# A change to a kernel

A Trainium2 kernel in raw Bass. Each change is traced through the code before it is run; then its result is given, and at the end why.

## The inputs

From the reference program:

~~~python
kernel_name = 'mk_flamingo_gated_d4_seqx_r8_1d4021'
~~~

The reference program's inputs, by name, type and shape:

~~~text
x: float32 [8, 256, 128]
ctx_1024: float32 [8, 256, 128]
mask_BxS2_if0: int32 [8, 256]
g_xattn: float32 [4]
g_ffn: float32 [4]
L0_ffn_ew: float32 [6, 3]
L0_ffn_act_w: float32 [6]
L0_ffn_We: float32 [20, 128, 128]
L0_ffn_be: float32 [20, 128]
L0_ffn_Wq: float32 [6, 128, 128]
L0_ffn_Wk: float32 [6, 128, 128]
L0_ffn_Wv: float32 [6, 128, 128]
L0_ffn_Wo: float32 [6, 128, 128]
L0_ffn_ln_g: float32 [128]
L0_ffn_ln_b: float32 [128]
L1_xattn_ln_gamma: float32 [128]
L1_xattn_ln_beta: float32 [128]
L1_xattn_w_q: float32 [128, 1024]
L1_xattn_w_kv: float32 [128, 2048]
L1_xattn_w_out: float32 [1024, 128]
L1_xattn_b_out: float32 [128]
L1_xattn_gate: float32 [1]
L1_ffn_clip_x: float32 [1]
L1_ffn_clip_down: float32 [1]
L1_ffn_w_gate: float32 [352, 128]
L1_ffn_w_up: float32 [352, 128]
L1_ffn_w_down: float32 [128, 352]
L2_xattn_W: float32 [128, 128]
L2_xattn_b: float32 [128]
L2_ffn_w1: float32 [512, 128]
L2_ffn_b1: float32 [512]
L2_ffn_w2: float32 [128, 512]
L2_ffn_b2: float32 [128]
L3_xattn_Wq: float32 [128, 128]
L3_xattn_bq: float32 [128]
L3_xattn_Wk: float32 [128, 128]
L3_xattn_bk: float32 [128]
L3_xattn_Wv: float32 [128, 128]
L3_xattn_bv: float32 [128]
L3_xattn_Wo: float32 [128, 128]
L3_xattn_bo: float32 [128]
L3_ffn_r1_w: float32 [64, 134]
L3_ffn_r1_b: float32 [64]
L3_ffn_r2_w: float32 [32, 64]
L3_ffn_w_up: float32 [32, 512, 128]
L3_ffn_w_down: float32 [32, 128, 256]
L3_ffn_a_up: float32 [16, 256, 128]
L3_ffn_a_down: float32 [16, 128, 128]
~~~

## The kernel

This version passes the check below. Parts that the changes do not touch are left out, as marked.

~~~python
from contextlib import ExitStack
import numpy as np
import concourse.bass as bass
from concourse import mybir
from concourse.alu_op_type import AluOpType as ALU
F32 = mybir.dt.float32
BF16 = mybir.dt.bfloat16
F32R = mybir.dt.float32r
U32 = mybir.dt.uint32
I32 = mybir.dt.int32
ACT = mybir.ActivationFunctionType
AX = mybir.AxisListType.X
RMAX = bass.bass_isa.ReduceOp.max
ds = bass.ds
P = 128
B, S, D = 8, 256, 128
NT = B * S // P
# ... lines 18 to 21 left out
class Flow:
# ... lines 23 to 34 left out
    def own(self, sem):
        n = self.name
        self.parts_in, self.kept = sem(n + "_parts_in"), sem(n + "_kept")
        self.stk_full, self.stk_hi, self.stk_done = sem(n + "_stk_full"), sem(n + "_stk_hi"), sem(n + "_stk_done")
        self.nmax_full, self.nmax_out = sem(n + "_nmax_full"), sem(n + "_nmax_out")
        self.top_in = [sem(n + "_top_in_first"), sem(n + "_top_in_second")]
        self.slots_in = [sem(f"{n}_slots_in_{k}") for k in range(self.ring)]
# ... lines 42 to 106 left out
def flamingo(nc, T, out):
    with ExitStack() as ctx:
        def sb(name, shape, dt=F32, scope=ctx):
            return scope.enter_context(nc.sbuf_tensor(name, shape, dt))
        sems = {}
        def sem(name):
            if name not in sems:
                sems[name] = ctx.enter_context(nc.semaphore(name))
            return sems[name]
        banks = ctx.enter_context(nc.psum_tensor("bank", [P, 8, 512], F32))
        bank = [banks[:, i, :] for i in range(8)]
        bank16 = [b.bitcast(BF16) for b in bank]
        ident = sb("ident", [P, P])
# ... lines 120 to 128 left out
        V = sb("V", [P, NT * 16 * 32])
# ... lines 130 to 163 left out
        stage_done = sem("stage_done")
        dma_in = sem("dma_in")
        dma_out = sem("dma_out")
        full = {"A": sem("full_act"), "D": sem("full_dve")}
        evac = {"A": sem("evac_act"), "D": sem("evac_dve")}
        ln_ask, ln_answer = sem("ln_ask"), sem("ln_answer")
        dve_chain, act_chain, pool_chain = sem("dve_chain"), sem("act_chain"), sem("pool_chain")
        sm_full, max_done = sem("sm_full"), sem("max_done")
        for L in attentions:
            L.own(sem)
        st_full, exp_done, pv_done, norm_done = sem("st_full"), sem("exp_done"), sem("pv_done"), sem("norm_done")
        ot_free, rt_full = sem("ot_free"), sem("rt_full")
        mean_ask, mean_full = sem("mean_ask"), sem("mean_full")
        class Seat:
# ... lines 178 to 187 left out
            def link(self, ins):
                self.links += 1
                ins.then_inc(self.chain, 1)
                self.eng.wait_ge(self.chain, self.links)
            def barrier(self):
                self.barriers += 1
                self.eng.drain().then_inc(stage_done, 1)
                self.eng.wait_ge(stage_done, 5 * self.barriers)
            def settle(self):
                for who in "AD":
                    if self.emptied[who]:
                        self.eng.wait_ge(evac[who], self.emptied[who])
            def follow(self):
                for who in "AD":
                    past = [c for w, c in self.uses[:-3] if w == who]
                    if past:
                        self.eng.wait_ge(evac[who], past[-1])
# ... lines 205 to 209 left out
            def fill(self, who):
                j = self.next_bank(who)
                if j >= 8:
                    w, c = self.uses[j - 8]
                    self.eng.wait_ge(evac[w], c)
                return j % 8
            def take(self, who, me):
                j = self.next_bank(who)
                if who != me:
                    return None
                self.eng.wait_ge(full[me], self.emptied[me])
                return j % 8
        def rstd_dve(v, var, n, eps, scale):
# ... lines 223 to 225 left out
            d.drain().then_inc(ln_ask, 1)
# ... lines 227 to 236 left out
        def bc(ap, shape):
            return ap.to_broadcast(shape)
# ... lines 239 to 265 left out
        t_full, t_done, u_full, u_done = sem("t_full"), sem("t_done"), sem("u_full"), sem("u_done")
        y_full, y_done = sem("y_full"), sem("y_done")
        wd_in, w_full, w_hi, w_done = sem("wd_in"), sem("w_full"), sem("w_hi"), sem("w_done")
# ... lines 269 to 299 left out
        def flow_pool(g, L, base):
            e = g.eng
            for kind, u, j in L.events():
# ... lines 303 to 320 left out
                elif kind == "S" and L.node:
# ... lines 322 to 326 left out
                    for k in range(2):
# ... lines 328 to 331 left out
                        e.tensor_tensor(lo, node, hi.bitcast(F32), ALU.subtract).then_inc(L.parts_in, 1)
        def flow_pe(p, L, base):
# ... lines 334 to 357 left out
            def mask_a(g):
                if g > Pb + 1:
                    pe.wait_ge(max_done, g - 1)
                for t in range(2):
                    o = t * S + t * P
                    for x in range(2):
                        pe.matmul(bank[L.first(g - Pb) + x][:, o:o + P], identb[:, :], cmask[:, 0, :], start=(t == 0), stop=False,
                                  skip_group_check=True)
            for kind, u, j in L.events():
# ... lines 367 to 369 left out
                if kind == "W":
                    b = turning(kind, u, j)
                    pe.wait_ge(wd_in, 2 * u + 2)
                    for k in range(3):
                        e_ = NODES[u][k][0]
                        w = wd[:, k, :] if k < 2 else Wn[:, 2, u, :]
                        pe.matmul(b[:, k * P:(k + 1) * P], WeT[:, e_, :], w, start=True, stop=True,
                                  skip_group_check=True)
                        last = pe.matmul(b[:, 3 * P + k:3 * P + k + 1], w, beT[:, e_:e_ + 1], start=True, stop=True,
                                         skip_group_check=True)
# ... lines 380 to 489 left out
        def flow_act(a, L, base):
            act = a.eng
            Pb, Ub = base["P"], base["U"]
            place = L.banks()
            for kind, u, j in L.events():
# ... lines 495 to 503 left out
                elif kind == "O":
                    act.wait_ge(pv_done, (Pb + L.pairs * u) // 2 + 2 * (j + 1))
                    act.copy(OT[:].rearrange("p k q -> p (k q)"), bank[4]).then_inc(ot_free, 1)
# ... lines 507 to 540 left out
        def flow_dve(v, L, base):
            d = v.eng
            Pb, Ub = base["P"], base["U"]
            place = L.banks()
            for kind, u, j in L.events():
                g = Pb + L.pairs * u + j
                c, n = u // B, u % B
                if kind == "A":
# ... lines 549 to 551 left out
                    A = banks[:, L.first(j):L.first(j) + 2, :]
# ... lines 553 to 576 left out
                elif kind == "R":
# ... lines 578 to 586 left out
                    d.tensor_tensor(y.rearrange("p t (x d) -> p t x d", d=L.dh), o[:, :, :, 0:L.dh],
                                    bc(R, [P, 2, 8, L.dh]), ALU.mult).then_inc(norm_done, 1)
                elif kind == "W":
# ... lines 590 to 593 left out
                    for k in range(2):
                        d.scalar_tensor_tensor(out=wst[:, par, k, 1, :], in0=b[:, k * P:(k + 1) * P], scalar=e_[k],
                                               in1=wst[:, par, k, 0, :].bitcast(F32), op0=ALU.mult,
                                               op1=ALU.subtract)
# ... lines 598 to 603 left out
        def setup_sp(s):
            e = s.eng
            e.dma_start(X[:], x_rows).then_inc(dma_in, 16)
            e.dma_start(ident[:], T["c_ident"]).then_inc(dma_in, 16)
            e.dma_start(cmaskf[:], T["c_mask"].rearrange("a p k -> p a k")).then_inc(dma_in, 16)
            e.dma_start(bmean[:], T["c_bmean"]).then_inc(dma_in, 16)
            e.dma_start(gates[:, 0:4], T["g_xattn"].rearrange("(a n) -> a n", a=1).to_broadcast([P, 4])).then_inc(dma_in, 16)
            e.dma_start(gates[:, 4:8], T["g_ffn"].rearrange("(a n) -> a n", a=1).to_broadcast([P, 4])).then_inc(dma_in, 16)
# ... lines 612 to 617 left out
        def setup_dve(v):
            v.eng.wait_ge(dma_in, 16 * v.count("in", N_IN))
            v.link(v.eng.tensor_copy(identb[:], ident[:]))
# ... lines 621 to 628 left out
        def rotate(seat, src, dst, tmp):
            e = seat.eng
            for j in range(2):
# ... lines 632 to 635 left out
                c = bc(rope[:, 0, j, :].unsqueeze(1).unsqueeze(1), sh)
                s = bc(rope[:, 1, j, :].unsqueeze(1).unsqueeze(1), sh)
# ... lines 638 to 641 left out
                e.tensor_tensor(ye, t1, t2, ALU.subtract)
# ... lines 643 to 675 left out
        def l0x_dve(v):
# ... lines 677 to 684 left out
            v.link(d.tensor_tensor(xc, xs, bc(bank[0][:, 0:256].unsqueeze(2), sh), ALU.subtract))
# ... lines 686 to 690 left out
            v.link(d.tensor_tensor(xc, xc, bc(st3[:].unsqueeze(2), sh), ALU.mult))
# ... lines 692 to 715 left out
        def transposes_pe(p, src, who="ADAD"):
            for c, w in enumerate(who):
                p.follow()
                b = p.fill(w)
                for k in range(4):
                    last = p.eng.transpose(bank[b][:, k * P:(k + 1) * P], src(4 * c + k), ident[:, :])
                last.then_inc(full[w], 1)
        def cols_pe(p, weight, srcT, who="ADAD"):
            for c, w in enumerate(who):
                p.follow()
                b = p.fill(w)
                p.eng.matmul(bank[b][0:weight.shape[1], :], weight, srcT[:, c * 512:(c + 1) * 512],
                             start=True, stop=True).then_inc(full[w], 1)
        def rows_pe(p, srcT, weight, who="ADAD"):
            for c, w in enumerate(who):
                p.follow()
                b = p.fill(w)
                for k in range(4):
                    t = 4 * c + k
                    last = p.eng.matmul(bank[b][:, k * P:(k + 1) * P], srcT[:, t * P:(t + 1) * P], weight,
                                        start=True, stop=True, skip_group_check=True)
                last.then_inc(full[w], 1)
        def empty(seat, me, put, who="ADAD"):
            for c, w in enumerate(who):
                b = seat.take(w, me)
                if b is not None:
                    put(c, bank[b][:, :]).then_inc(evac[me], 1)
        def put_plain(seat, me, dst):
            def put(c, b):
                o = dst[:, c * 512:(c + 1) * 512]
                return seat.eng.copy(o, b) if me == "A" else seat.eng.tensor_copy(o, b)
# ... lines 747 to 754 left out
        def put_v(seat, me, L):
            def put(c, b):
                o = v_view(L)[:, 4 * c:4 * c + 4, :, 0:L.dh].rearrange("p t h d -> p (t h) d")
                i = b.rearrange("p (x d) -> p x d", d=L.dh)
                return seat.eng.copy(o, i) if me == "A" else seat.eng.tensor_copy(o, i)
# ... lines 760 to 762 left out
        s1 = ExitStack()
        nodes = sb("nodes", [P, 6, B * S], scope=s1)
        WeT = sb("WeT", [P, 20, D], scope=s1)
        spare = V[:, NT * 8 * 32 + 24 * D:NT * 16 * 32].rearrange("p (a c) -> p a c", c=D)
        WeS, lng = spare[:, 0:6], spare[:, 6:8]
# ... lines 768 to 787 left out
        def row_bc(name, n):
            return T[name].rearrange("(a n) -> a n", a=1).to_broadcast([P, n])
        def l0f_sp(s):
            e = s.eng
            loads = [(WeT[:], T["L0_WeT"]),
# ... lines 793 to 797 left out
                     (ew[:], T["L0_ffn_ew"].rearrange("(a c) k -> a (c k)", a=1).to_broadcast([P, 18])),
# ... lines 799 to 810 left out
        def l0f_pool(g):
# ... lines 812 to 815 left out
            for c in range(6):
                e.tensor_tensor(WeS[:, c], WeS[:, c], bc(ew[:, 3 * c:3 * c + 1], [P, D]), ALU.mult)
                g.link(e.tensor_tensor(Wn[:, 3, c], Wn[:, 3, c], bc(actw[:, c:c + 1], [P, D]), ALU.mult))
# ... lines 819 to 823 left out
        def l0f_pe(p):
# ... lines 825 to 827 left out
            p.settle()
# ... lines 829 to 845 left out
        def l0f_dve(v):
# ... lines 847 to 861 left out
            v.link(d.tensor_tensor(Qf[:], Qf[:], bc(lng[:, 0].unsqueeze(1), sh_), ALU.mult))
            v.link(d.tensor_tensor(Qf[:], Qf[:], bc(lng[:, 1].unsqueeze(1), sh_), ALU.add))
# ... lines 864 to 868 left out
        s2 = ExitStack()
# ... lines 870 to 889 left out
        p_full, hi_done, lo_done = sem("p_full"), sem("hi_done"), sem("lo_done")
        vch_full, vch_free = sem("vch_full"), sem("vch_free")
        nm_in, nm_full, nm_free = sem("nm_in"), sem("nm_full"), sem("nm_free")
        l1_sm, l1_max, l1_st, l1_exp, l1_pv = sem("l1_sm"), sem("l1_max"), sem("l1_st"), sem("l1_exp"), sem("l1_pv")
        pair_done, key_sum = sem("pair_done"), sem("key_sum")
        eo_full, eo_copy, et_full, eo_free = sem("eo_full"), sem("eo_copy"), sem("et_full"), sem("eo_free")
        def order1():
            out = [("V", 0, 0), ("V", 0, 1), ("V", 1, 0), ("V", 1, 1)]
            for u in range(-1, UNITS):
                a, b = u + 1 < UNITS, u >= 0
                for j in range(4):
# ... lines 901 to 910 left out
                    if b and j >= 2:
                        out.append(("G", u, j - 2))
                    elif u >= 1 and j == 0:
                        out.append(("G", u - 1, 3))
                    if u >= 2 and u % 2 == 0 and j >= 2:
                        out.append(("E" if j == 2 else "T", u // 2 - 1, 0))
                if a:
                    out.append(("A", u + 1, 3))
                if b:
                    out += [("W", u, 3), ("G", u, 2)]
                if a:
                    out.append(("N", u + 1, 0))
            return out + [("G", UNITS - 1, 3), ("E", B - 1, 0), ("T", B - 1, 0)]
# ... lines 924 to 935 left out
        def l1x_pool(g):
            e = g.eng
            def eye(c):
                return bc(ident[:, c:c + 8].unsqueeze(2), [P, 8, P])
# ... lines 940 to 954 left out
        def l1x_pe(p):
# ... lines 956 to 959 left out
            p.settle()
            for kind, u, j in order1():
                g = 4 * u + j
                b, r = u // 2, u % 2
                if kind == "P":
                    if g > 0:
                        pe.wait_ge(lo_done, g)
                    w = slice(((4 * r) + j) * P, ((4 * r) + j + 1) * P)
                    pe.matmul(bank[5][:, 0:S], w_q[:, w], xnT[:, b * S:(b + 1) * S],
                              start=True, stop=True, skip_group_check=True)
                    pe.matmul(bank[5][:, S:2 * S], w_kv[:, w], ctxA[:, b * S:(b + 1) * S],
                              start=True, stop=True, skip_group_check=True).then_inc(p_full, 1)
# ... lines 972 to 981 left out
                elif kind == "A":
# ... lines 983 to 985 left out
                    for t in range(2):
                        for x in range(2):
                            y = qk_hi[64 * x:64 * x + 64, r, j]
                            last = pe.matmul(bank[x][:, t * S:(t + 1) * S], y[:, t * P:(t + 1) * P], y[:, S:2 * S],
                                             start=(t == 0), stop=True, skip_group_check=True)
# ... lines 991 to 999 left out
                elif kind == "B":
# ... lines 1001 to 1005 left out
                    for t in range(2):
                        k = slice(S + t * P, S + (t + 1) * P)
                        for f in range(4):
                            for x in range(2):
                                rs = slice(64 * x, 64 * x + 64)
# ... lines 1011 to 1013 left out
                                last = pe.matmul(bank[2 + x][:, t * S:(t + 1) * S], w, m, start=(t == 0 and f == 0),
                                                 stop=(f == 3), skip_group_check=True)
                    last.then_inc(l1_st, 1)
                elif kind == "W":
# ... lines 1018 to 1023 left out
                    for k in range(2):
                        for x in range(2):
                            pe.matmul(y[64 * x:64 * x + 64, 0:S], Vr[:, u % 8, k, 2 * j + x, :],
                                      Pp[:, g % 4, x, k * S:(k + 1) * S], start=(k == 0), stop=(k == 1),
                                      skip_group_check=True)
                    pe.wait_ge(key_sum, g + 1)
                    for x in range(2):
                        last = pe.matmul(y[64 * x:64 * x + 64, S:2 * S], ones[:, 0:64], Psum[:, g % 2, x, :],
                                         start=True, stop=True, skip_group_check=True)
                    last.then_inc(l1_pv, 1)
                elif kind == "E":
# ... lines 1035 to 1037 left out
                    for c in range(8):
                        last = pe.matmul(bank[6][:, 0:S], w_out[:, c, :], AnT[:, u % 2, c, :], start=(c == 0),
                                         stop=(c == 7), skip_group_check=True)
                    last.then_inc(eo_full, 1)
                elif kind == "T":
                    pe.wait_ge(eo_copy, u + 1)
                    for t in range(2):
                        last = pe.transpose(bank[6][:, S + t * P:S + (t + 1) * P], outT[:, t * P:(t + 1) * P],
                                            ident[:, :])
                    last.then_inc(et_full, 1)
            p.barrier()
        def l1x_act(a):
# ... lines 1050 to 1056 left out
            for kind, u, j in order1():
                g = 4 * u + j
                if kind == "P":
                    act.wait_ge(p_full, g + 1)
                    act.copy(qk_hi[:, u % 2, j, :], bank[5]).then_inc(hi_done, 1)
                elif kind == "V":
                    act.wait_ge(vch_full, 2 * u + j + 1)
                    act.copy(Vr[:, u % 8, j].rearrange("p h d -> p (h d)"), bank[6]).then_inc(vch_free, 1)
# ... lines 1065 to 1070 left out
                elif kind == "E":
                    act.wait_ge(eo_full, u + 1)
                    act.copy(outT[:], bank[6][:, 0:S]).then_inc(eo_copy, 1)
            a.barrier()
        def l1x_dve(v):
# ... lines 1076 to 1083 left out
            v.link(d.tensor_tensor(X[:], X[:], bc(brow[:].unsqueeze(1), [P, NT, D]), ALU.add))
            for kind, u, j in order1():
# ... lines 1086 to 1088 left out
                if kind == "P":
                    d.wait_ge(hi_done, g + 1)
                    d.tensor_tensor(qk_lo[:, r, j, :], bank[5], qk_hi[:, r, j, :].bitcast(F32),
                                    ALU.subtract).then_inc(lo_done, 1)
                elif kind == "A":
# ... lines 1094 to 1097 left out
                    if j == 3:
# ... lines 1099 to 1101 left out
                        top = bc(m.unsqueeze(2), [P, 2, 2, 8])
                        d.tensor_scalar(NMr[:, :, :, 0:8], top, -1.0, None, ALU.mult).then_inc(nm_in, 1)
                        d.wait_ge(nm_in, 3 * u + 1)
                        for x in range(2):
                            d.scalar_tensor_tensor(out=NMr[:, :, x, 8:16], in0=m, scalar=-1.0, in1=NMr[:, :, x, 0:8],
                                                   op0=ALU.mult, op1=ALU.subtract).then_inc(nm_in, 1)
# ... lines 1108 to 1110 left out
                elif kind == "G":
# ... lines 1112 to 1132 left out
        s3 = ExitStack()
# ... lines 1134 to 1156 left out
        all_ask, all_done = sem("all_ask"), sem("all_done")
# ... lines 1158 to 1183 left out
        def round_clip(v, src, dst, tmp, lo, hi):
            d = v.eng
            v.link(d.tensor_scalar(tmp, src, ROUND, ROUND, ALU.add, ALU.subtract))
# ... lines 1187 to 1195 left out
        def everywhere(v, k):
            v.eng.drain().then_inc(all_ask, 1)
            v.eng.wait_ge(all_done, v.count("all"))
        def ffn_dve(v, Q):
# ... lines 1200 to 1202 left out
            top = {"apply_absolute_value": Q.gated}
# ... lines 1204 to 1206 left out
            v.link(d.tensor_reduce(top1[:, 0:1], flat(Qf), AX, ALU.max, **top))
# ... lines 1208 to 1219 left out
            v.link(d.tensor_tensor(W, W, bc(Iw.unsqueeze(2), [fb, 4 * nw, D]), ALU.mult))
# ... lines 1221 to 1227 left out
            if not Q.gated:
                v.link(d.reciprocal(iw1[:, 0], sw1[:, 0]))
                v.link(d.tensor_tensor(b1c[:], b1c[:], iw1[:, 0], ALU.mult))
                v.link(d.tensor_scalar(b1c[:], b1c[:], ROUND, ROUND, ALU.add, ALU.subtract))
# ... lines 1232 to 1235 left out
            for c in range(4):
                for k in range(4):
                    i = 4 * c + k
                    o = hT[0:fb, k, c * 512:(c + 1) * 512]
                    v.take("A", "D")
                    if Q.gated:
                        b = v.take("D", "D")
                        d.wait_ge(evac["A"], v.emptied["A"])
                        d.scalar_tensor_tensor(out=o, in0=bank[b][0:fb, :], scalar=sw1[0:fb, 1, k:k + 1],
                                               in1=gact[0:fb, i % 2, :], op0=ALU.mult,
                                               op1=ALU.mult).then_inc(evac["D"], 1)
                        d.wait_ge(evac["D"], v.emptied["D"])
                    else:
                        d.wait_ge(evac["A"], v.emptied["A"])
                    last = d.tensor_reduce(most[0:fb, i:i + 1], o, AX, ALU.max, **top)
# ... lines 1251 to 1256 left out
            if not Q.gated:
                v.link(d.reciprocal(sw2[:, 1:2], sw2[:, 0:1]))
                v.link(d.tensor_tensor(b2c[:], b2c[:], sw2[:, 1:2], ALU.mult))
                v.link(d.tensor_scalar(b2c[:], b2c[:], ROUND, ROUND, ALU.add, ALU.subtract))
                v.link(d.tensor_tensor(b2c[:], b2c[:], sw2[:, 0:1], ALU.mult))
                v.link(d.tensor_scalar(diag[:, 1], ident[:], b2c[:, 0:1], g, ALU.mult, ALU.mult))
            v.link(d.tensor_scalar(diag[:, 0], ident[:], sw2[:, 0:1], g, ALU.mult, ALU.mult))
# ... lines 1264 to 1271 left out
            v.settle()
            if not Q.gated:
                v.link(d.tensor_tensor(X[:], X[:], bc(orow[:, 1].unsqueeze(1), [P, NT, D]), ALU.add))
            v.settle()
            def add_rows(c, b):
                t = O[:, 4 * c:4 * c + 4, :]
                v.link(d.tensor_tensor(t, b.rearrange("p (t c) -> p t c", c=D),
                                       bc(orow[:, 0].unsqueeze(1), [P, 4, D]), ALU.mult))
# ... lines 1280 to 1282 left out
        FFN_T = "ADAD"
        def ffn_put_t(seat, me, Q):
            fb = Q.fb
            cp = seat.eng.copy if me == "A" else seat.eng.tensor_copy
# ... lines 1287 to 1296 left out
        def ffn_pe(p, Q):
# ... lines 1298 to 1302 left out
            p.settle()
            for c, w in enumerate(FFN_T):
                b = bank16[p.fill(w)]
# ... lines 1306 to 1315 left out
                last.then_inc(full[w], 1)
            p.settle()
            for c in range(4):
                for k in range(4):
                    for i, w in enumerate("AD" if Q.gated else "A"):
                        b = bank[p.fill(w)]
                        pe.matmul(b[0:fb, :], w1T[:, i, k, 0:fb], xqT[:, c * 512:(c + 1) * 512],
                                  start=True, stop=True).then_inc(full[w], 1)
            p.barrier()
            p.settle()
            b = bank[p.fill("D")]
            for i in range(1 if Q.gated else 2):
                last = pe.matmul(b[:, i * P:(i + 1) * P], ones[:, :], diag[:, i], start=True, stop=True,
                                 skip_group_check=True)
            if Q.gated:
                last = pe.matmul(b[:, P:2 * P], ones[:, :], diag[:, 0], start=True, stop=True,
                                 skip_group_check=True)
            last.then_inc(full["D"], 1)
            for c in range(4):
                b = bank[p.fill("D")]
                for t in range(4):
                    for k in range(4):
                        last = pe.matmul(b[:, t * P:(t + 1) * P], hq[0:fb, k, (4 * c + t) * P:(4 * c + t + 1) * P],
                                         w2T[0:fb, k, :], start=(k == 0), stop=(k == 3), skip_group_check=True)
                last.then_inc(full["D"], 1)
            p.barrier()
        def ffn_act(a, Q):
# ... lines 1343 to 1351 left out
            a.settle()
            for c in range(4):
                for k in range(4):
                    i = 4 * c + k
                    b = a.take("A", "A")
                    if Q.gated:
                        if i >= 2:
                            act.wait_ge(evac["D"], a.emptied["D"] - 1)
                        act.activation(gact[0:fb, i % 2, :], bank[b][0:fb, :], ACT.Silu,
                                       scale=sw1[0:fb, 0, k:k + 1]).then_inc(evac["A"], 1)
                        a.take("D", "A")
                    else:
                        act.activation(hT[:, k, c * 512:(c + 1) * 512], bank[b][:, :], ACT.Relu,
                                       scale=sw1[:, 0, k:k + 1], bias=b1c[:, k:k + 1]).then_inc(evac["A"], 1)
            a.barrier()
            for _ in range(5):
                a.take("D", "A")
            a.barrier()
        def x_loads(k):
            if k == 2:
                return [(Kf[:], T["ctx_1024"].rearrange("b (t p) c -> p (b t) c", p=P)),
                        (wx[:, 3], T["L2_WT"]), (bx[:, 3], row_bc("L2_xattn_b", D)),
                        (padi[:], T["mask_BxS2_if0"].unsqueeze(0).to_broadcast([16, B, S])),
                        (L2.rowk[:], T["c_rows"])]
            return ([(ctxT[:], T["ctxT"])] + [(wx[:, i], T[f"L3_W{n}T"]) for i, n in enumerate("qkvo")]
                    + [(bx[:, i], row_bc(f"L3_xattn_b{n}", D)) for i, n in enumerate("qkvo")]
# ... lines 1378 to 1386 left out
        def x_pool(g, k):
            L = attentions[k]
            values_ones(g, L)
            if k == 3:
                g.eng.drain().then_inc(v_blank, 1)
            loaded(g, len(x_loads(k)))
            queries_blank(g, L)
            if k == 2:
                g.link(g.eng.tensor_copy(v_view(L)[:, :, :, 0:L.dh], Kf[:].rearrange("p t (h d) -> p t h d", d=L.dh)))
                g.link(g.eng.tensor_scalar(padr[:], padi[:], 1.0, MASKED, ALU.is_equal, ALU.mult))
# ... lines 1397 to 1428 left out
        ln_ready, v_blank = sem("ln_ready"), sem("v_blank")
        def x_dve(v, k):
# ... lines 1431 to 1434 left out
            if k == 3:
                d.drain().then_inc(ln_ready, 1)
                empty(v, "D", put_plain(v, "D", ocol))
                def biased(dst, i):
                    def put(c, b):
                        n = D // L.dh
                        if i == 2:
                            o = v_view(L)[:, 4 * c:4 * c + 4, :, 0:L.dh]
                            r = bx[:, i].rearrange("p (h d) -> p h d", d=L.dh).unsqueeze(1)
                            return d.tensor_tensor(o, b.rearrange("p (t h d) -> p t h d", t=4, d=L.dh),
                                                   bc(r, [P, 4, n, L.dh]), ALU.add)
                        return d.tensor_tensor(dst[:, 4 * c:4 * c + 4, :], b.rearrange("p (t c) -> p t c", t=4),
                                               bc(bx[:, i].unsqueeze(1), [P, 4, D]), ALU.add)
                    return put
                for i, dst in enumerate((Qf, Kf, V)):
# ... lines 1450 to 1454 left out
            v.link(d.tensor_tensor(X[:], X[:], bc(bx[:, 3].unsqueeze(1), [P, NT, D]), ALU.add))
# ... lines 1456 to 1465 left out
        E, G, CAP, HID = 32, 16, 80, 64
        assert CAP == int(1.25 * B * S / E)
        NTOK = B * S
        s5 = ExitStack()
        st = sb("st", [P, NT, 8], scope=s5)
        stT = sb("stT", [8, NTOK], scope=s5)
        xfT = sb("xfT", [P, NTOK], scope=s5)
        hr = Pt[0:HID, 0:4, :].rearrange("p i c -> p (i c)")
# ... lines 1474 to 1480 stand in the diff
        i8 = sb("i8", [P, NT, 8], U32, scope=s5)
        i2 = sb("i2", [P, 2, NT], scope=s5)
        col = sb("col", [P, 4, NT], scope=s5)
        XG = sb("XG", [P, NT, D + 2], scope=s5)
        vals = sb("vals", [E, 2, CAP], scope=s5)
        idx = sb("idx", [E, CAP], U32, scope=s5)
        slot = sb("slot", [CAP, 2, E], scope=s5)
        sloti = sb("sloti", [CAP, E], U32, scope=s5)
        RING = 8
        xg = sb("xg", [CAP, RING, D + 2], scope=s5)
        xeT = sb("xeT", [P, 2, CAP], scope=s5)
        sil = sb("sil", [P, 2, 3, CAP], scope=s5)
        he = sb("he", [P, 2, 3, CAP], scope=s5)
# ... lines 1494 to 1505 stand in the diff
        m_up_full, m_sil, m_h = sem("m_up_full"), sem("m_sil"), sem("m_h")
        m_y_full, m_rows = sem("m_y_full"), sem("m_rows")
        m_w = [sem(f"m_weights{i}") for i in range(NW)]
        m_g = [sem(f"m_gathered{i}") for i in range(RING)]
# ... lines 1510 to 1515 stand in the diff
            return V[:, 1920 * i:1920 * (i + 1)] if i < WV else Wg[:, i - WV, :]
# ... lines 1517 to 1523 stand in the diff
            for dst, src in moe_loads():
                e.dma_start(dst, src).then_inc(dma_in, 16)
            s.count("in", 6)
            for y in ("s_y_even", "s_y_odd"):
                e.dma_start(T[y][0:2 * NTOK].rearrange("(p r) c -> p (r c)", p=P),
                            T["c_zero"].to_broadcast([P, 2 * NTOK * D // P])).then_inc(m_zero, 16)
            for i in range(5):
                e.dma_start(weights(i), T["L3_experts"][i]).then_inc(m_w[i], 16)
# ... lines 1532 to 1546 stand in the diff
                for b, y in enumerate(("s_y_even", "s_y_odd")):
                    e.dma_start(Yl[:, 4 * c:4 * c + 4, b],
                                T[y][1024 * c:1024 * (c + 1)].rearrange("(t p a) c -> p t a c", p=P, a=2)
                                ).then_inc(m_fin[c], 16)
            for c in range(4):
                e.wait_ge(m_x, c + 1)
                e.dma_start(out.rearrange("b (t p) c -> p (b t) c", p=P)[:, 4 * c:4 * c + 4],
                            X[:, 4 * c:4 * c + 4]).then_inc(dma_out, 16)
            s.count("out", 4)
            s.barrier()
        def moe_pool(g):
            e = g.eng
            g.count("in", 6)
# ... lines 1560 to 1565 stand in the diff
            for k in range(RING):
                gather(k)
            for k in range(E):
                e.wait_ge(m_rows, 2 * k + 2)
                if k >= 2:
                    e.wait_ge(m_put[(k - 2) % 4], 16 * ((k - 2) // 4 + 1))
                e.indirect_dma_start(out=T["s_y_odd" if k % 2 else "s_y_even"],
                                     out_offset=bass.IndirectOffsetOnAxis(ap=dsti[:, k % 4:k % 4 + 1], axis=0),
                                     in_=ye[:, k % 4, :], in_offset=None).then_inc(m_put[k % 4], 16)
                if k + RING < E:
                    gather(k + RING)
            g.barrier()
        def moe_pe(p):
# ... lines 1579 to 1582 left out
            for c, w in enumerate("ADAD"):
                b = bank[p.fill(w)]
                for k in range(4):
                    last = pe.transpose(b[0:7, k * P:(k + 1) * P], st[:, 4 * c + k, 0:7], ident[:, :])
                last.then_inc(full[w], 1)
            p.settle()
            for c in range(4):
                b = bank[p.fill("A")]
                o = slice(c * 512, (c + 1) * 512)
                pe.matmul(b[0:HID, :], r1[:, :], xfT[:, o], start=True, stop=False)
                pe.matmul(b[0:HID, :], r1s[0:7, :], stT[0:7, o], start=False, stop=True).then_inc(full["A"], 1)
            p.settle()
            b = bank[p.fill("D")]
            for t in range(NT):
                last = pe.matmul(b[:, t * E:(t + 1) * E], hr[:, t * P:(t + 1) * P], r2[:, :], start=True,
# ... lines 1598 to 1608 stand in the diff
                last = pe.transpose(b[0:CAP, k * E:(k + 1) * E], vals[:, k, :], ident[0:E, 0:E])
            last.then_inc(full["D"], 1)
            for k in range(3):
                pe.matmul(bank[k], ident[:, :], xfT[:, 512 * k:512 * k + 512], start=True, stop=True)
            p.settle()
            p.barrier()
            def turn(e):
                pe.wait_ge(m_g[e % RING], 16 * (e // RING) + 16)
                if e >= 1:
                    pe.wait_ge(m_xt_free, e)
                pe.transpose(bank[4][:, 0:CAP], xg[:, e % RING, 0:D], ident[0:CAP, 0:CAP]).then_inc(m_xt_full, 1)
            def up(e):
                q, g = e % 2, e // 2
                w = weights(g)
                pe.wait_ge(m_w[g % NW], 16 * (g // NW) + 16)
# ... lines 1624 to 1626 left out
                for k in range(6):
                    o = q * 512 + k * P if k < 2 else 1536 if k == 2 else q * 512 + (k - 1) * P if k < 5 else 1664
                    last = pe.matmul(bank[5 + q][:, k * CAP:(k + 1) * CAP], w[:, o:o + P], xeT[:, q, :], start=True,
                                     stop=True, skip_group_check=True)
                last.then_inc(m_up_full, 1)
            def down(e):
                q = e % 2
                w = weights(e // 2)
# ... lines 1635 to 1637 left out
                for k in range(3):
                    o = 1024 + q * 256 + k * P if k < 2 else 1792
                    last = pe.matmul(bank[2 + q][0:CAP, 0:D], he[:, q, k, :], w[:, o:o + P], start=(k == 0),
                                     stop=(k == 2))
                last.then_inc(m_y_full, 1)
# ... lines 1643 to 1645 left out
            for e in range(E):
                if e + 2 < E:
                    turn(e + 2)
                if e + 1 < E:
# ... lines 1650 to 1652 left out
        def moe_act(a):
# ... lines 1654 to 1660 left out
            for c, w in enumerate("ADAD"):
                b = a.take(w, "A")
                if b is not None:
                    act.copy(stT[0:7, c * 512:(c + 1) * 512], bank[b][0:7, :]).then_inc(evac["A"], 1)
            for c in range(4):
                b = a.take("A", "A")
                act.activation(hr[:, c * 512:(c + 1) * 512], bank[b][0:HID, :], ACT.Gelu).then_inc(evac["A"], 1)
            a.take("D", "A")
# ... lines 1669 to 1678 stand in the diff
            def across(e):
                act.wait_ge(m_xt_full, e + 1)
# ... lines 1681 to 1686 stand in the diff
                    across(e + 1)
                act.wait_ge(m_up_full, e + 1)
                if e >= 2:
# ... lines 1690 to 1695 stand in the diff
            ln_dve(v, X, Qf, 1e-5)
            v.link(d.memset(st[:], 1.0))
            m, var = moments(v, Qf)
            v.link(d.tensor_scalar(st[:, :, 0], m, 0.5, None, ALU.mult))
            v.link(d.tensor_scalar(col[:, 2], var, float(D) / (D - 1), None, ALU.mult))
            v.link(d.tensor_tensor(col[:, 3], st[:, :, 0], st[:, :, 0], ALU.mult))
            v.link(d.tensor_tensor(col[:, 3], col[:, 3], var, ALU.add))
            v.link(d.tensor_scalar(col[:, 3], col[:, 3], float(D), None, ALU.mult))
            d.drain().then_inc(ln_ask, 1)
# ... lines 1705 to 1707 left out
            v.link(d.scalar_tensor_tensor(out=O[:], in0=Qf[:], scalar=-1e-6, in1=O[:], op0=ALU.is_gt, op1=ALU.mult))
# ... lines 1709 to 1722 left out
            for c, w in enumerate("ADAD"):
                b = v.take(w, "D")
                if b is not None:
                    d.tensor_copy(stT[0:7, c * 512:(c + 1) * 512], bank[b][0:7, :]).then_inc(evac["D"], 1)
            for c in range(4):
                v.take("A", "D")
            b = v.take("D", "D")
            lg = bank[b][:, :].rearrange("p (t e) -> p t e", e=E)
            she = [P, NT, E]
            m = col[:, 0]
            v.link(d.tensor_reduce(m, lg, AX, ALU.max))
            d.tensor_tensor(pr[:], lg, bc(m.unsqueeze(2), she), ALU.subtract).then_inc(evac["D"], 1)
            v.settle()
            d.drain().then_inc(ln_ask, 1)
            d.wait_ge(ln_answer, v.count("ln"))
            v.link(d.tensor_reduce(m, pr[:], AX, ALU.add))
            v.link(d.reciprocal(m, m))
            v.link(d.tensor_tensor(pr[:], pr[:], bc(m.unsqueeze(2), she), ALU.mult))
            for t in range(NT):
                last = d.max(t8[:, t, :], pr[:, t, :])
            v.link(last)
            for t in range(NT):
                last = d.max_index(i8[:, t, :], t8[:, t, :], pr[:, t, :])
# ... lines 1746 to 1752 stand in the diff
            v.link(d.tensor_tensor(pr[:], pr[:], hit[:, 0], ALU.mult))
            v.link(d.scalar_tensor_tensor(out=hit[:, 0], in0=hit[:, 0], scalar=-1.0, in1=pr[:],
                                          op0=ALU.add, op1=ALU.add))
            v.link(d.tensor_tensor(m.unsqueeze(2), t8[:, :, 0:1], t8[:, :, 1:2], ALU.add))
            v.link(d.reciprocal(XG[:, :, D:D + 1], m.unsqueeze(2)))
# ... lines 1758 to 1788 stand in the diff
                if e >= 2:
                    d.wait_ge(m_y_full, e - 1)
                b = bank[5 + q][:, 3 * CAP:6 * CAP].rearrange("p (k s) -> p k s", k=3)
                d.tensor_tensor(he[:, q, 0:2], sil[:, q, 0:2], b[:, 0:2], ALU.mult).then_inc(m_h, 1)
                d.scalar_tensor_tensor(out=he[:, q, 2], in0=sil[:, q, 2], scalar=0.05, in1=b[:, 2],
                                       op0=ALU.mult, op1=ALU.mult).then_inc(m_h, 1)
            def back(e):
                u, x = e % 4, e % RING
# ... lines 1797 to 1802 stand in the diff
                d.tensor_scalar(ye[:, u, :], bank[2 + e % 2][0:CAP, 0:D], xg[:, x, D:D + 1], slot[:, 0, e:e + 1],
                                ALU.mult, ALU.mult).then_inc(m_rows, 1)
            front(0)
            for e in range(E):
# ... lines 1807 to 1812 stand in the diff
                d.wait_ge(m_fin[c], 32)
                two = Yl[:, 4 * c:4 * c + 4]
                v.link(d.tensor_tensor(two[:, :, 0], two[:, :, 0], two[:, :, 1], ALU.add))
                v.link(d.tensor_tensor(y, two[:, :, 0, 0], two[:, :, 0, 1], ALU.add))
                d.scalar_tensor_tensor(out=x, in0=y, scalar=g, in1=x, op0=ALU.mult, op1=ALU.add).then_inc(m_x, 1)
            v.barrier()
        def finish_sp(s):
# ... lines 1820 to 1888 left out
def constants():
# ... lines 1890 to 1897 left out
    return {"c_rows": rows, "c_zero": np.zeros((1, 2 * B * S * D // P), np.float32), "c_iota": np.arange(B * S, dtype=np.float32)[None, :], "c_ident": np.eye(P, dtype=np.float32), "c_mask": mask, "c_bmean": bmean, "c_rope": rope}
def kernel(**inputs):
# ... lines 1900 to 1921 left out
    laid["L3_experts"] = _np.ascontiguousarray(
        _np.concatenate([up_, down_, laid["L3_ffn_a_up"].transpose(0, 2, 1), laid["L3_ffn_a_down"].transpose(0, 2, 1)], 2))
    laid.update(constants())
    arrays, T = {}, {}
    for name, a in laid.items():
        arrays[f"in_{name}"] = a
        T[name] = nc.dram_tensor(f"in_{name}", a.shape, _mybir.dt.from_np(a.dtype), kind="ExternalInput").ap()
    T["s_heads"] = nc.dram_tensor("s_heads", (B, 16, S, 8), F32, kind="Internal").ap()
# ... lines 1930 to 1935 stand in the diff
    return r.results[0]["x_out"]
~~~

## The check

Each version is built for the chip and then run in the instruction-level simulator with its race detector on. The run must end, and the outputs must be finite and agree with the reference within bounds. A version can fail by a data race, a semaphore race, a deadlock, NaN or inf, wrong values, a read of memory that it has not written, or a refusal by the build. The simulator fills memory that was never written with NaN and refuses most reads of bytes that still belong to an earlier tile.

## Change 1, to the kernel above

~~~diff
--- before.py
+++ after.py
@@ -1474,7 +1474,7 @@
         r1 = sb("r1", [P, HID], scope=s5)
         r1s = sb("r1s", [8, HID], scope=s5)
         r2 = sb("r2", [HID, E], scope=s5)
-        iotaE = sb("iotaE", [P, E], scope=s5)
+        iotaE = sb("iotaE", [P, 4 * CAP + 1], scope=s5)
         pr = sb("pr", [P, NT, E], scope=s5)
         hit = sb("hit", [P, 2, NT, E], scope=s5)
         t8 = sb("t8", [P, NT, 8], scope=s5)
@@ -1494,12 +1494,18 @@
         ye = sb("ye", [CAP, 4, D], scope=s5)
         dsti = sb("dsti", [CAP, 4], U32, scope=s5)
         rowS = sb("rowS", [CAP, E], scope=s5)
-        live = sb("live", [CAP, E], scope=s5)
+        spare = sb("spare", [CAP, E], scope=s5)
+        best = sb("best", [P, CAP], scope=s5)
+        besti = sb("besti", [P, CAP], U32, scope=s5)
+        token = sb("token", [P, CAP], scope=s5)
+        cand = sb("cand", [E, 2, 4 * CAP], scope=s5)
+        tokB = sb("tokB", [CAP, 8, 4 * CAP], scope=s5)
+        same = sb("same", [CAP, 2, 4 * CAP], scope=s5)
+        found = sb("found", [CAP, E], scope=s5)
         dump = sb("dump", [CAP, 1], scope=s5)
         NW, WV = 9, 4
         Wg = sb("Wg", [P, NW - WV, 1920], scope=s5)
-        with ExitStack() as s6:
-            sc = sb("sc", [E, 2, NTOK], scope=s6)
+        sc = sb("sc", [P, 2, 512], scope=s5)
         Yl = V[:].rearrange("p (t a b c) -> p t a b c", t=NT, a=2, b=2)
         s5.close()
         m_xt_full, m_xt_free = sem("m_xt_full"), sem("m_xt_free")
@@ -1510,6 +1516,9 @@
         m_put = [sem(f"m_put{i}") for i in range(4)]
         m_fin = [sem(f"m_final{i}") for i in range(4)]
         m_zero, m_x = sem("m_zero"), sem("m_x")
+        m_best, m_cand, m_token = sem("m_best"), sem("m_cand"), sem("m_token")
+        m_tok = [sem(f"m_tokens{i}") for i in range(8)]
+        m_same, m_found, m_index, m_row = sem("m_same"), sem("m_found"), sem("m_index"), sem("m_row")
         xg_out = sem("xg_out")
         def weights(g):
             i = g % NW
@@ -1517,7 +1526,7 @@
         def moe_loads():
             return [(r1[:], T["L3_r1T"][0:D]), (r1s[0:6], T["L3_r1T"][D:D + 6]),
                     (r1s[6:7], T["L3_ffn_r1_b"].rearrange("(a n) -> a n", a=1)), (r2[:], T["L3_r2T"]),
-                    (iotaE[:], T["c_iota"][:, 0:E].to_broadcast([P, E])),
+                    (iotaE[:], T["c_iota"][:, 0:4 * CAP + 1].to_broadcast([P, 4 * CAP + 1])),
                     (dump[:], T["c_iota"][:, 0:CAP].rearrange("a n -> n a"))]
         def moe_sp(s):
             e = s.eng
@@ -1532,15 +1541,30 @@
             s.barrier()
             s.barrier()
             e.dma_start(T["s_rows"].rearrange("(t p) c -> p t c", p=P), XG[:]).then_inc(xg_out, 16)
+            e.wait_ge(xg_out, 16)
+            e.wait_ge(m_best, 1)
+            for c in range(4):
+                e.dma_start(cand[:, 0, CAP * c:CAP * c + CAP], best[32 * c:32 * c + 32]).then_inc(m_cand, 16)
+            e.wait_ge(m_best, 2)
+            for c in range(4):
+                e.dma_start(T["s_cand"][:, CAP * c:CAP * c + CAP], token[32 * c:32 * c + 32]).then_inc(m_token, 16)
+            e.wait_ge(m_token, 64)
+            def tokens(k):
+                e.dma_start(tokB[:, k % 8], T["s_cand"][k:k + 1].to_broadcast([CAP, 4 * CAP])).then_inc(m_tok[k % 8], 16)
+            for k in range(8):
+                tokens(k)
             for i in range(5, NW):
                 e.dma_start(weights(i), T["L3_experts"][i]).then_inc(m_w[i], 16)
-            e.wait_ge(xg_out, 16)
             e.wait_ge(m_zero, 32)
             s.barrier()
             s.barrier()
-            for i in range(NW, G):
-                e.wait_ge(m_y_full, 2 * (i - NW + 1))
-                e.dma_start(weights(i), T["L3_experts"][i]).then_inc(m_w[i % NW], 16)
+            for k in range(8, E):
+                e.wait_ge(m_same, k - 7)
+                tokens(k)
+                if k >= 12 and k % 2 == 0 and k // 2 - 6 < G - NW:
+                    i = k // 2 - 6 + NW
+                    e.wait_ge(m_y_full, 2 * (i - NW + 1))
+                    e.dma_start(weights(i), T["L3_experts"][i]).then_inc(m_w[i % NW], 16)
             for u in range(4):
                 e.wait_ge(m_put[u], 16 * (E // 4))
             for c in range(4):
@@ -1560,6 +1584,7 @@
             for _ in range(4):
                 g.barrier()
             def gather(k):
+                e.wait_ge(m_index, k + 1)
                 e.indirect_dma_start(out=xg[:, k % RING, :], out_offset=None, in_=T["s_rows"],
                                      in_offset=bass.IndirectOffsetOnAxis(ap=sloti[:, k:k + 1], axis=0)
                                      ).then_inc(m_g[k % RING], 16)
@@ -1598,11 +1623,12 @@
                                  stop=True, skip_group_check=True)
             last.then_inc(full["D"], 1)
             p.barrier()
-            for c, w in enumerate("ADAD"):
-                b = bank[p.fill(w)]
+            b = bank[p.fill("D")]
+            for c in range(4):
                 for k in range(4):
-                    last = pe.transpose(b[0:E, k * P:(k + 1) * P], hit[:, 0, 4 * c + k, :], ident[:, :])
-                last.then_inc(full[w], 1)
+                    last = pe.matmul(b[E * c:E * c + E, k * P:(k + 1) * P], hit[:, 0, 4 * c + k, :], ident[:, :],
+                                     start=True, stop=True, skip_group_check=True)
+            last.then_inc(full["D"], 1)
             p.barrier()
             b = bank[p.fill("D")]
             for k in range(2):
@@ -1669,10 +1695,7 @@
             act.wait_ge(ln_ask, a.count("ln"))
             act.activation(pr[:], pr[:], ACT.Exp).then_inc(ln_answer, 1)
             a.barrier()
-            for c, w in enumerate("ADAD"):
-                b = a.take(w, "A")
-                if b is not None:
-                    act.copy(sc[:, 0, c * 512:(c + 1) * 512], bank[b][0:E, :]).then_inc(evac["A"], 1)
+            a.take("D", "A")
             a.barrier()
             a.take("D", "A")
             a.barrier()
@@ -1681,6 +1704,11 @@
                 if e >= 2:
                     act.wait_ge(m_up_full, e - 1)
                 act.copy(xeT[:, e % 2, :], bank[4][:, 0:CAP]).then_inc(m_xt_free, 1)
+            def find(e):
+                act.wait_ge(m_same, e + 1)
+                act.activation(same[:, e % 2], same[:, e % 2], ACT.Copy, accum_out=found[:, e:e + 1]).then_inc(m_found, 1)
+            for e in range(RING + 1):
+                find(e)
             across(0)
             for e in range(E):
                 if e + 1 < E:
@@ -1690,6 +1718,8 @@
                     act.wait_ge(m_h, 2 * e - 2)
                 act.activation(sil[:, e % 2], bank[5 + e % 2][:, 0:3 * CAP].rearrange("p (k s) -> p k s", k=3),
                                ACT.Silu).then_inc(m_sil, 1)
+                if e + RING + 1 < E:
+                    find(e + RING + 1)
             a.barrier()
         def moe_dve(v):
             d = v.eng
@@ -1746,7 +1776,7 @@
             v.link(last)
             v.link(d.tensor_copy(i2[:], i8[:, :, 0:2].rearrange("p t a -> p a t")))
             for k in range(2):
-                last = d.tensor_tensor(hit[:, k], bc(iotaE[:].unsqueeze(1), she),
+                last = d.tensor_tensor(hit[:, k], bc(iotaE[:, 0:E].unsqueeze(1), she),
                                        bc(i2[:, k].unsqueeze(2), she), ALU.is_equal)
             v.link(last)
             v.link(d.tensor_tensor(hit[:, 0], hit[:, 0], hit[:, 1], ALU.add))
@@ -1758,31 +1788,54 @@
             d.tensor_copy(XG[:, :, D + 1:D + 2], i2[:, 0].unsqueeze(2))
             v.link(d.tensor_copy(XG[:, :, 0:D], Qf[:]))
             v.barrier()
-            for c, w in enumerate("ADAD"):
-                b = v.take(w, "D")
-                if b is not None:
-                    d.tensor_copy(sc[:, 0, c * 512:(c + 1) * 512], bank[b][0:E, :]).then_inc(evac["D"], 1)
-            v.settle()
-            for k in range(CAP // 8):
-                o = slice(8 * k, 8 * k + 8)
-                a_, b_ = sc[:, k % 2, :], sc[:, 1 - k % 2, :]
-                v.link(d.max(vals[:, 0, o], a_))
-                v.link(d.max_index(idx[:, o], vals[:, 0, o], a_))
-                if k < CAP // 8 - 1:
-                    v.link(d.match_replace(b_, vals[:, 0, o], a_, -3.0e38))
+            b = v.take("D", "D")
+            v.link(d.tensor_copy(sc[:, 0], bank[b][:, :]))
+            def top(values, places, lists):
+                for k in range(CAP // 8):
+                    o = slice(8 * k, 8 * k + 8)
+                    a_, b_ = lists[:, k % 2, :], lists[:, 1 - k % 2, :]
+                    v.link(d.max(values[:, o], a_))
+                    last = d.max_index(places[:, o], values[:, o], a_)
+                    if k < CAP // 8 - 1:
+                        last = d.match_replace(b_, values[:, o], a_, -3.0e38)
+                    v.link(last)
+            top(best, besti, sc)
+            d.drain().then_inc(m_best, 1)
+            v.link(d.tensor_copy(token[:], besti[:]))
+            for c in range(1, 4):
+                o = slice(E * c, E * c + E)
+                last = d.tensor_scalar(token[o], token[o], 512.0 * c, None, ALU.add)
+            v.link(last)
+            d.drain().then_inc(m_best, 1)
+            d.wait_ge(m_cand, 64)
+            top(vals[:, 0], idx, cand)
             v.link(d.tensor_scalar(vals[:, 0], vals[:, 0], 0.0, None, ALU.max))
+            v.link(d.tensor_scalar(cand[:, 0, 0:CAP], vals[:, 0], 0.0, None, ALU.is_gt))
             v.link(d.tensor_copy(vals[:, 1], idx[:]))
+            v.link(d.scalar_tensor_tensor(out=vals[:, 1], in0=vals[:, 1], scalar=1.0, in1=cand[:, 0, 0:CAP], op0=ALU.add,
+                                          op1=ALU.mult))
             v.barrier()
             b = v.take("D", "D")
             v.link(d.tensor_copy(slot[:], bank[b][0:CAP, 0:2 * E].rearrange("p (a e) -> p a e", a=2)))
-            d.tensor_copy(sloti[:], slot[:, 1]).then_inc(evac["D"], 1)
             v.link(d.tensor_scalar(dump[:], dump[:], 2.0, float(2 * NTOK), ALU.mult, ALU.add))
-            d.tensor_scalar(live[:], slot[:, 0], 0.0, None, ALU.is_gt)
-            v.link(d.tensor_scalar(rowS[:], slot[:, 1], 2.0, dump[:], ALU.mult, ALU.subtract))
-            v.link(d.tensor_tensor(rowS[:], rowS[:], live[:], ALU.mult))
-            v.link(d.tensor_scalar(rowS[:], rowS[:], dump[:], None, ALU.add))
+            d.tensor_scalar(spare[:], slot[:, 0], 0.0, dump[:], ALU.is_le, ALU.mult).then_inc(evac["D"], 1)
             v.settle()
             v.barrier()
+            def look(e):
+                d.wait_ge(m_tok[e % 8], 16 * (e // 8) + 16)
+                if e >= 2:
+                    d.wait_ge(m_found, e - 1)
+                d.scalar_tensor_tensor(out=same[:, e % 2], in0=iotaE[0:CAP, 1:4 * CAP + 1], scalar=slot[:, 1, e:e + 1],
+                                       in1=tokB[:, e % 8], op0=ALU.is_equal, op1=ALU.mult).then_inc(m_same, 1)
+            def place(e):
+                d.wait_ge(m_found, e + 1)
+                d.tensor_copy(sloti[:, e:e + 1], found[:, e:e + 1]).then_inc(m_index, 1)
+                d.scalar_tensor_tensor(out=rowS[:, e:e + 1], in0=found[:, e:e + 1], scalar=2.0, in1=spare[:, e:e + 1],
+                                       op0=ALU.mult, op1=ALU.add).then_inc(m_row, 1)
+            look(0)
+            for e in range(RING):
+                look(e + 1)
+                place(e)
             def front(e):
                 q = e % 2
                 d.wait_ge(m_sil, e + 1)
@@ -1797,6 +1850,7 @@
                 d.wait_ge(m_g[x], 16 * (e // RING) + 16)
                 if e >= 4:
                     d.wait_ge(m_put[u], 16 * (e // 4))
+                d.wait_ge(m_row, e + 1)
                 d.scalar_tensor_tensor(out=dsti[:, u:u + 1], in0=xg[:, x, D + 1:D + 2], scalar=iotaE[0:CAP, e:e + 1],
                                        in1=rowS[:, e:e + 1], op0=ALU.not_equal, op1=ALU.add).then_inc(m_rows, 1)
                 d.wait_ge(m_y_full, e + 1)
@@ -1807,6 +1861,10 @@
                 if e + 1 < E:
                     front(e + 1)
                 back(e)
+                if e + RING < E:
+                    if e + RING + 1 < E:
+                        look(e + RING + 1)
+                    place(e + RING)
             g = gates[:, 7:8]
             for c in range(4):
                 x, y = X[:, 4 * c:4 * c + 4], O[:, 4 * c:4 * c + 4]
@@ -1930,6 +1988,7 @@
     T["s_rows"] = nc.dram_tensor("s_rows", (B * S, D + 2), F32, kind="Internal").ap()
     for y in ("s_y_even", "s_y_odd"):
         T[y] = nc.dram_tensor(y, (2 * B * S + 2 * 80, D), F32, kind="Internal").ap()
+    T["s_cand"] = nc.dram_tensor("s_cand", (32, 4 * 80), F32, kind="Internal").ap()
     out = nc.dram_tensor("x_out", (B, S, D), F32, kind="ExternalOutput").ap()
     flamingo(nc, T, out)
     r = _run(nc, [arrays], core_ids=[0])
~~~

### Trace

1. The hunks, in order.
- `iotaE` widens from [P,32] to [P,321].
- `live` goes. `spare`, `best`, `besti`, `token`, `cand`, `tokB`, `same` and `found` come, and `sc` becomes [P,2,512] in `s5`.
- New semaphores: `m_best`, `m_cand`, `m_token`, `m_tok[8]`, `m_same`, `m_found`, `m_index`, `m_row`.
- The `iotaE` load widens.
- SP gains candidate and token DMAs, and its later weight loads are interleaved with `tokens(k)`.
- Pool's `gather` waits on `m_index`.
- PE replaces four "ADAD" banks of transposes by one "D" bank of 16 matmuls.
- ACT replaces its copies by `a.take("D", "A")` and adds `find`.
- DVE slices `iotaE`, does a two-level top-80, adds `look`/`place`, and waits on `m_row` in `back`.
- DRAM gains `s_cand` (32, 320).

2. Space. Per partition, added: `iotaE` 1156 B, `best`, `besti` and `token` 960 B, `cand` 2560, `tokB` 10240, `same` 2560, `found` 128, `sc` 4096. `spare` replaces `live` at equal size. Sum 21700 B, against the old `sc` of 2*2048*4 = 16384 B that was allocated last. The net is about 5.2 KiB; the total cannot be formed because allocations are left out.

3. Is the name `spare` harmful? `WeS, lng = spare[:, 0:6], spare[:, 6:8]` takes its views at once, before the rebinding. Whether lines 768 to 787 use `spare` in a closure is left out. The printed uses close.

4. PE bank of scores. For c=0,k=0 the output is `b[0:32, 0:128]`; for c=3,k=3 it is `b[96:128, 384:512]`. The stationary operand is `hit[:, 0, 4*c+k, :]`, 128 by 32, and the moving one is the identity, so each result is a transpose. Each has `start=True` and nothing accumulates. By the Trainium skill's PSUM page, clearing touches bits, not data, so earlier columns keep their values. The output start at 32c is a legal column tile. One bank holds 512 fp32. Values are sound.

5. Are all seats agreed on the bank count? PE: `b = bank[p.fill("D")]` and one `last.then_inc(full["D"], 1)`. ACT: `a.take("D", "A")`. DVE: `v.take("D", "D")`. One use each, so bank rotation and `full["D"]` agree.

6. The other half of the protocol is the evacuation increment. `settle` executes `self.eng.wait_ge(evac[who], self.emptied[who])`, and `fill` waits on the count recorded in `uses`. Every consumed bank therefore needs one `evac` increment. The printed code shows it: `put(c, bank[b][:, :]).then_inc(evac[me], 1)`, the `stT` copies, and `d.tensor_tensor(pr[:], ...).then_inc(evac["D"], 1)` followed by `v.settle()`.

7. Count through the changed region. Let evac["D"] and emptied["D"] be N after that `pr` settle. Old version: two D takes for the scores with two increments on `d.tensor_copy(sc...)` give N+2; one take for the slots with one increment on `sloti` gives N+3 against N+3. New version: the score take raises emptied["D"] to N+1. Its reader is `v.link(d.tensor_copy(sc[:, 0], bank[b][:, :]))`. Does `link` supply the missing increment? It is `ins.then_inc(self.chain, 1)` and a wait on the chain, so only `dve_chain` rises. evac["D"] stays N.

8. Is it made up later? `top(best, besti, sc)` only links; the drains increment `m_best`; the `token` operations link. After the barrier, `b = v.take("D", "D")` raises emptied["D"] to N+2. `v.link(... slot ...)` and `v.link(... dump ...)` increment the chain. `d.tensor_scalar(spare[:], ...).then_inc(evac["D"], 1)` takes evac["D"] to N+1. The next line, `v.settle()`, waits for N+2. The region is printed without a gap. PE increments `full`, not `evac`, and ACT increments evac["A"] only. Nobody supplies the last one.

9. Could evac["D"] run one ahead, so that N is really N+1? Some evacuations are left out, including lines 205 to 209 where the counters are kept. In the old version every printed take pairs with one increment, and a surplus would make every settle pass before its bank was emptied. Nothing printed supports a surplus.

10. Who else stops? PE runs `p.settle()` after the slot transposes and the three residual matmuls, and waits on the same N+2. It never reaches its `p.barrier()`. SP, Pool and ACT reach that barrier and wait on `5 * self.barriers`. No engine is left to move evac["D"].

11. Is that point reached? SP waits for `m_best` 1, then issues four candidate DMAs of 16 each, 64 in all. DVE waits for `m_cand` 64. SP waits `m_best` 2, stores tokens, waits `m_token` 64, reads `s_cand` back and loads rows 0 to 7. Its next barrier comes after that. DVE's second top-80 needs only `m_cand`. No cycle stands before the settle. The drains place `best` and `token` in SBUF before SP reads.

12. Inside `top`, `max_index` carries no increment before `match_replace`. Both read `a_` and `values`, and their outputs `places` and `b_` are distinct. The next round's `max` follows a link on `match_replace`, and VectorE is a strict FIFO per the skill's VectorE and TensorE queue notes. The last round links `max_index` itself. No fault shows.

13. The expert loop, briefly. `look(0)`, then `look(e+1)`, `place(e)` for e=0..7 need m_found 1..8, and ACT runs `find` 0..8 on m_same 1..9; `look(8)` needs m_found 7 and tok[0] at 32, from SP's `tokens(8)` after m_same 1. For e=31, `place(31)` is issued at e=23 and ACT's `find(31)` at e=22. Value logic: empty picks give slot 0, no match in 1..320, found 0, row `dump`. This part would run if it were reached.

14. Weighing. The riskier-looking ring of tokens closes. The score bank's evacuation increment is missing on every schedule, and the settles on DVE and PE ask for a value one above what is produced. The forecast is a hang there, before any expert runs. The residual doubt is a left-out counter detail.

Verdict before the run: it deadlocks (chance of passing: 4 in 100).

### Result

The version deadlocked.

~~~text
DeadlockException: Deadlock detected!
simulate(): machine quiescent with 5 timeline(s) still parked — deadlock:
  Core 0: PE is stuck at I-19326 (Drain, just before kernel.py:1645): evac_dve (Sem106) is 68 and must be >= 69. Everything found on this core that adds to it has run; DVE I-6668 (TensorScalarPtr, kernel.py:1821) is the last in program order.
  Core 0: DVE is stuck at I-6671 (Drain, just before kernel.py:1828): evac_dve (Sem106) is 68 and must be >= 69. Everything found on this core that adds to it has run; DVE I-6668 (TensorScalarPtr, kernel.py:1821) is the last in program order.
  Core 0: ACT is stuck at I-22406 (EventSemaphore, just before kernel.py:1709): stage_done (Sem100) is 138 and must be >= 140. PL I-2705 (Drain, just after kernel.py:1597) would add 1, but comes 159 instructions after I-2419, where PL is stuck; 6 more instructions would add to it.
  Core 0: PL is stuck at I-2419 (EventSemaphore, just before kernel.py:1588): stage_done (Sem100) is 138 and must be >= 140. ACT I-22658 (Drain, just after kernel.py:1719) would add 1, but comes 158 instructions after I-22406, where ACT is stuck; 6 more instructions would add to it.
  Core 0: SP is stuck at I-1222 (EventSemaphore, just before kernel.py:1553): stage_done (Sem100) is 138 and must be >= 140. PL I-2705 (Drain, just after kernel.py:1597) would add 1, but comes 159 instructions after I-2419, where PL is stuck; 6 more instructions would add to it.
~~~

## Trying a fix

Step 7 found it: the score copy increments `dve_chain` only, leaving evac_dve at 68 against the 69 awaited by PE and DVE; the other three await stage_done 140. The patch also mends two orders: likely reuse of the slot bank by residual matmuls, and `find(9)` before `sil` of expert 1.

~~~diff
--- before.py
+++ after.py
@@ -1635,7 +1635,7 @@
                 last = pe.transpose(b[0:CAP, k * E:(k + 1) * E], vals[:, k, :], ident[0:E, 0:E])
             last.then_inc(full["D"], 1)
+            p.settle()
             for k in range(3):
                 pe.matmul(bank[k], ident[:, :], xfT[:, 512 * k:512 * k + 512], start=True, stop=True)
-            p.settle()
             p.barrier()
             def turn(e):
@@ -1719,6 +1719,6 @@
                 act.activation(sil[:, e % 2], bank[5 + e % 2][:, 0:3 * CAP].rearrange("p (k s) -> p k s", k=3),
                                ACT.Silu).then_inc(m_sil, 1)
-                if e + RING + 1 < E:
-                    find(e + RING + 1)
+                if e >= 1 and e + RING < E:
+                    find(e + RING)
             a.barrier()
         def moe_dve(v):
@@ -1790,5 +1790,6 @@
             v.barrier()
             b = v.take("D", "D")
-            v.link(d.tensor_copy(sc[:, 0], bank[b][:, :]))
+            d.tensor_copy(sc[:, 0], bank[b][:, :]).then_inc(evac["D"], 1)
+            v.settle()
             def top(values, places, lists):
                 for k in range(CAP // 8):
~~~

The copy supplies the missing increment. Settling first protects slots if three fewer bank turns put them in banks 0 to 2. In the loop, `find(9)` needed `look(9)`, behind `front(1)`, which needs `m_sil` 2, issued by ACT after `find(9)`. Now `find(9)` follows expert 1's `sil`, `find(31)` comes at e=23, and `place(e + RING)` still gets its count. Left-out lines and untested candidate values remain the risk. Chance of passing: 85 in 100.

The patched version passed the check.

The pass confirms the three edits together. The added count cures the hang; the patched version was not run on a chip. The `find` shift mends a cycle recounted from the printed loops, and ACT now runs no `find` at e=0. Settling before the residual matmuls gives up their overlap with the slot reads. It rests on a guess at left-out bank counts, and no run tested it or the shift alone.

## Why change 1 failed

The deciding rule comes from the code: each turn of a counted bank needs one evacuation increment on the engine that empties it, carried by the instruction that reads the bank or by one ordered after that read, and `link` adds only to the chain semaphore. In the earlier passing kernel DVE's score copies incremented `evac["D"]`, and for the slots the `sloti` copy did so, after the linked copy that reads the bank. A chip would hang too, since no instruction is left to add the missing count.

The added `v.settle()` also orders the score copy before `top`, in place of the link.

A second rule governs the loop: an engine must not wait for work that its partner issues only after a signal which the first engine sends later. No run showed that cycle, since the first hang comes before the loop.

The trace in hindsight. The forecast was right, by the real cause; steps 7, 8 and 10 decided it, and 68 against 69 settles step 9's doubt about a surplus. The version was built and ran as far as this hang, so the space total that step 2 could not form was not the fault.

Step 13 is false: "This part would run if it were reached". At e=0 ACT issues `sil` (`m_sil` 1), then `find(9)`, which needs `m_same` 10. DVE has issued `look` 0 to 8, so 9, and `look(9)` follows `front(1)`, which needs `m_sil` 2. That is a second deadlock, which no run showed. In the patched version ACT's first `find` in the loop is `find(9)` at e=1, after the second `sil`. Step 14's "ring of tokens closes" overlooked it too.

Step 5 compares the seats' bank counts but not the residual matmuls, which write banks 0 to 2 without `fill`. Whether the slots fall there depends on left-out lines.

To carry over. When a change reroutes the reader of a counted bank, match every turn of a bank with one evacuation increment by the engine that empties it, up to the next wait that counts it. When it interleaves new waits into two engines' loops, write out both engines' issue order for the first trips and wherever a guard changes.
